# A change to a kernel

A Trainium2 kernel in raw Bass. Each change is traced through the code before it is run; then its result is given, and at the end why.

## The inputs

From the reference program:

~~~python
kernel_name = 'mk_decoder_preln_d1_seqx_r4_6d44ad'
~~~

The reference program's inputs, by name, type and shape:

~~~text
x: float32 [8, 512, 512]
ctx_1024: float32 [8, 64, 256]
mask_BxS2_bf1: bool [8, 64]
L0_attn_Wq: float32 [16, 512, 32]
L0_attn_bq: float32 [16, 32]
L0_attn_Wk: float32 [16, 512, 32]
L0_attn_bk: float32 [16, 32]
L0_attn_Wv: float32 [16, 512, 32]
L0_attn_bv: float32 [16, 32]
L0_attn_Wo: float32 [512, 512]
L0_attn_bo: float32 [512]
L0_xattn_Wq: float32 [512, 2048]
L0_xattn_Wk: float32 [256, 1024]
L0_xattn_Wv: float32 [256, 1024]
L0_xattn_Wo: float32 [2048, 512]
L0_ffn_A: float32 [8, 64, 512]
L0_ffn_Bw: float32 [8, 512, 64]
L0_ffn_Wg: float32 [8, 512]
~~~

## The kernel

This version passes the check below. Parts that the changes do not touch are left out, as marked.

~~~python
import concourse.bass as bass
from concourse import mybir
from concourse.alu_op_type import AluOpType as ALU
from contextlib import ExitStack
F32 = mybir.dt.float32
F32R = mybir.dt.float32r
F16 = mybir.dt.float16
BF16 = mybir.dt.bfloat16
U8 = mybir.dt.uint8
ACT = mybir.ActivationFunctionType
AX = mybir.AxisListType.X
P = 128
B, T, D = 8, 512, 512
TT = T // P
KT = D // P
H, HD = 16, D // 16
QUADS = H * HD // P
HQ = H // QUADS
XH, XG, XD = 16, 8, 128
S = 64
DC = 256
CT = DC // P
E, R = 8, 64
# ... lines 24 to 26 left out
def raw(ap):
    return ap.bitcast(F32)
def product(nc, out, lhs, rhs, start, stop):
    pairs = [(lhs[0], rhs[0]), (lhs[0], rhs[1]), (lhs[1], rhs[0])]
    for n, (a, b) in enumerate(pairs):
        last = nc.tensor.matmul(out, a, b, start=start and n == 0, stop=stop and n == 2)
    return last
def wait_all(engine, *waits):
    values = [v if isinstance(v, int) else engine.snap(v) for _, v in waits]
    for (sem, _), v in zip(waits, values):
        engine.wait_ge(sem, v)
def cross_products(nc, w_group, ctx_t, m_dram, vw_dram, w_self, self_split):
# ... lines 39 to 42 left out
    USES, BANKS = 2 + HH * KT + BP * HH, 6
    assert USES % BANKS == 0
    BS = B * S
    with ExitStack() as ctx:
        def sb(name, shape, dt):
            return ctx.enter_context(nc.sbuf_tensor("c_" + name, shape, dt))
        def sem(name):
            return ctx.enter_context(nc.semaphore("c_" + name))
# ... lines 51 to 53 left out
        w_hi, w_lo = (sb(f"w_{n}", [P, 2, COLS], F32R) for n in ("hi", "lo"))
# ... lines 55 to 59 left out
        bank = [ctx.enter_context(nc.psum_tensor(f"c_bank{n}", [P, 512], F32)) for n in range(BANKS)]
# ... lines 61 to 151 left out
        def _(dve):
            dve.wait_ge(ctx_hi_ready, 1)
            nc.vector.tensor_tensor(c_lo[:, :, :], c_raw[:, :, :], raw(c_hi[:, :, :]), ALU.subtract).then_inc(ctx_lo_ready, 1)
            def group(n, par):
                for kv in range(2):
                    dve.wait_ge(kv_hi_ready, n * 2 + kv + 1)
                    nc.vector.scalar_tensor_tensor(kv_lo[:, par, kv, :], bank[kv][:, :], XD ** -0.5 if kv == 0 else 1.0,
                                                   raw(kv_hi[:, par, kv, :]), ALU.mult, ALU.subtract)\
                        .then_inc(kv_lo_ready, 1)
                dve.wait_ge(m_stored, n * 16 + 16)
                for u in range(3, 2 + HH * KT, 2):
                    h, t = divmod(u - 2, KT)
                    dve.wait_ge(bank_full, n * USES + u + 1)
                    nc.vector.tensor_copy(m_out[:, :, t, h, :], bank[u % BANKS][:, :].rearrange("p (b s) -> p b s", b=B))\
                        .then_inc(m_by_dve, 1)
                dve.wait_ge(vw_stored, n * 64 + 64)
                for u in range(3 + HH * KT, USES, 2):
                    bp, h = divmod(u - 2 - HH * KT, HH)
                    dve.wait_ge(bank_full, n * USES + u + 1)
                    nc.vector.tensor_copy(vw_out[:, bp, h, :], bank[u % BANKS][:, :]).then_inc(vw_by_dve, 1)
            def split_self(k):
                dve.wait_ge(ws_hi_ready, 2 * k + 2)
                nc.vector.scalar_tensor_tensor(ws_lo[:, k, 0:D], ws_raw[:, k, 0:D], HD ** -0.5, raw(ws_hi[:, k, 0:D]),
                                               ALU.mult, ALU.subtract).then_inc(ws_lo_ready, 1)
                nc.vector.tensor_tensor(ws_lo[:, k, D:], ws_raw[:, k, D:], raw(ws_hi[:, k, D:]), ALU.subtract).then_inc(ws_lo_ready, 1)
            with dve.Fori(0, XG // 2 - 1) as i:
# ... lines 178 to 186 left out
        def _(pe):
            pe.wait_ge(ctx_lo_ready, 1)
            def group(n, par, first):
                pe.wait_ge(w_lo_ready, n + 1)
                def drained(u):
                    before, m = (u - BANKS, n) if u >= BANKS else (u - BANKS + USES, n - 1)
                    if u < BANKS and first:
                        return
                    if before < 2:
                        pe.wait_ge(kv_lo_ready, m * 2 + before + 1)
                    elif before < 2 + HH * KT:
                        pe.wait_ge((m_by_act, m_by_dve)[before % 2], m * 4 + (before - 2) // 2 + 1)
                    else:
                        pe.wait_ge((vw_by_act, vw_by_dve)[before % 2], m * 4 + (before - 2 - HH * KT) // 2 + 1)
                for kv, kind in enumerate("kv"):
                    drained(kv)
                    for t in range(CT):
                        last = product(nc, bank[kv][:, :], [wslice(w, par, kind)[:, t, :] for w in (w_hi, w_lo)],
                                       [c[:, t, :] for c in (c_hi, c_lo)], t == 0, t == CT - 1)
                    last.then_inc(bank_full, 1)
                pe.wait_ge(kv_lo_ready, n * 2 + 1)
                for u in range(2, 2 + HH * KT):
                    h, t = divmod(u - 2, KT)
                    drained(u)
                    product(nc, bank[u % BANKS][:, :], [wslice(w, par, "q")[:, h, t * P:(t + 1) * P] for w in (w_hi, w_lo)],
                            [k[:, par, 0, :] for k in (kv_hi, kv_lo)], True, True).then_inc(bank_full, 1)
                pe.wait_ge(kv_lo_ready, n * 2 + 2)
                for u in range(2 + HH * KT, USES):
                    bp, h = divmod(u - 2 - HH * KT, HH)
                    drained(u)
                    product(nc, bank[u % BANKS][:, :], [v[:, par, 1, bp * P:(bp + 1) * P] for v in (kv_hi, kv_lo)],
                            [wslice(w, par, "o")[:, h, :] for w in (w_hi, w_lo)], True, True).then_inc(bank_full, 1)
            group(0, 0, True)
            group(1, 1, False)
            with pe.Fori(1, XG // 2) as i:
                group(i * 2, 0, False)
                group(i * 2 + 1, 1, False)
def units_of_batch():
    out = []
    for q in range(QUADS):
        for i in range(TT):
            step = max(1, TT // (i + 1)) if i < 2 else 1
            step = min(step, HQ)
# ... lines 230 to 260 stand in the diff
    ENDS = [q * TT + i if heads[-1] == HQ - 1 else None for q, i, heads in UNITS]
    with ExitStack() as ctx:
        def sb(name, shape, dt):
            return ctx.enter_context(nc.sbuf_tensor("a_" + name, shape, dt))
        def pb(name):
            return ctx.enter_context(nc.psum_tensor("a_" + name, [P, 512], F32))
        def sem(name):
            return ctx.enter_context(nc.semaphore("a_" + name))
        w_hi, w_lo = self_split
        bias = sb("bias", [P, 3, QUADS], F32)
        bias_q = sb("bias_q", [P, QUADS], F32)
        bo_all = sb("bo_all", [P, D], F32)
        ident = sb("ident", [P, P], F32)
# ... lines 274 to 277 left out
        x_in = sb("x_in", [P, TT, D], F32)
        x_res = sb("x_res", [P, TT, D], F32)
        stats = sb("stats", [P, TT, 6], F32)
        moments = sb("moments", [P, TT, 2], F32)
        beat = sb("beat", [P, TT], F32)
        var_eps = sb("var_eps", [P, TT], F32)
        rstd = sb("rstd", [P, TT], F32)
# ... lines 285 to 291 stand in the diff
        v = sb("v", [P, TT, H, 3, HD], BF16)
        neg_max = sb("neg_max", [P, GROUPS * HQ], F32)
        sums = sb("sums", [P, GROUPS * HQ], F32)
        probs = sb("probs", [P, 2, T], F32)
        pt_hi, pt_lo = (sb(f"pt_{n}", [P, 2, T], F16) for n in ("hi", "lo"))
        y_sum = sb("y_sum", [P, 2, P], F32)
        y_rec = sb("y_rec", [P, 2, HQ], F32)
        y = sb("y", [P, TT, D], F32)
        gemm = [pb(f"gemm{n}") for n in range(2)]
        score = [pb(f"score{n}") for n in range(2)]
# ... lines 302 to 308 stand in the diff
        qk_hi_ready = sem("qk_hi_ready")
        stacked = [sem(f"stacked{n}") for n in range(2)]
        v1_ready, v2_ready, v_ready = sem("v1_ready"), sem("v2_ready"), sem("v_ready")
        score_full, max_ready, probs_ready = sem("score_full"), sem("max_ready"), sem("probs_ready")
        turned_full, pt_hi_ready, pt_ready = sem("turned_full"), sem("pt_hi_ready"), sem("pt_ready")
        y_full, y_summed, y_ready = sem("y_full"), sem("y_summed"), sem("y_ready")
        yt_hi_ready = sem("yt_hi_ready")
# ... lines 316 to 371 stand in the diff
            nc.gpsimd.memset(ident[:, :], 0.0).then_inc(consts_pool, 1)
            nc.gpsimd.memset(causal[:, :], 0.0).then_inc(consts_pool, 1)
            nc.gpsimd.memset(minus_half[:, :], -0.5).then_inc(consts_pool, 1)
            pool.wait_ge(consts_pool, 3)
            nc.gpsimd.affine_select(out=ident[:, :], in_=ident[:, :], compare_op=ALU.not_equal, fill=1.0,
                                    base=0, pattern=[[-1, P]], channel_multiplier=1).then_inc(consts_pool, 1)
            nc.gpsimd.affine_select(out=causal[:, :], in_=causal[:, :], compare_op=ALU.is_ge, fill=MASKED,
                                    base=0, pattern=[[-1, P]], channel_multiplier=1).then_inc(consts_pool, 1)
            pool.wait_ge(small_loaded, 32)
# ... lines 381 to 417 stand in the diff
                elif kind == "yt":
# ... lines 419 to 477 stand in the diff
            dve.wait_ge(consts_pool, 5)
            nc.vector.tensor_copy(ident_bf[:, :], ident[:, :]).then_inc(consts_ready, 1)
            nc.vector.tensor_copy(causal_bf[:, :], causal[:, :]).then_inc(consts_ready, 1)
            dve.wait_ge(small_loaded, 32)
            nc.vector.tensor_scalar(bias_q[:, :], bias[:, 0, :], HD ** -0.5, None, ALU.mult).then_inc(consts_ready, 1)
            dve.wait_ge(consts_ready, 3)
            def ln_stats(b, t):
                dve.wait_ge(x_loaded, b * 16 + 16)
                nc.vector.bn_stats(stats[:, t, :], x_in[:, t, :]).then_inc(stats_ready, 1)
            def ln_moments(b, t):
                dve.wait_ge(stats_ready, b * TT + t + 1)
                nc.vector.memset(beat[:, t:t + 1], 0.0).then_inc(moments_ready, 1)
                nc.vector.bn_aggr(moments[:, t, :], stats[:, t, :]).then_inc(moments_ready, 1)
            def ln_variance(b):
                dve.wait_ge(moments_ready, 2 * (b * TT + TT))
                nc.vector.tensor_scalar(var_eps[:, :], moments[:, :, 1], EPS, None, ALU.add).then_inc(var_ready, 1)
            def ln_normalise(b, t):
# ... lines 495 to 505 stand in the diff
                    ins = nc.vector.scalar_tensor_tensor(yt_lo[:, n, :], bank[:, :], bias[:, 2, n:n + 1], raw(yt_hi[:, n, :]),
# ... lines 507 to 523 stand in the diff
            def row_max(b, n):
                q, i, heads = UNITS[n]
                width, k = (i + 1) * P, len(heads)
                c = (q * TT + i) * HQ + heads[0]
# ... lines 528 to 583 stand in the diff
                ln_moments(0, t)
# ... lines 585 to 608 stand in the diff
                        last = nc.tensor.transpose(out[:, t * P:(t + 1) * P], (xn if kind == "xt" else y)[:, t, n * P:(n + 1) * P],
# ... lines 610 to 628 stand in the diff
                    pe.wait_ge(stacked[q % 2], (b * 2 + q // 2 + 1) * STACK_DMAS)
                width = (i + 1) * P
                st = stack[q % 2]
                for k, j in enumerate(heads):
                    at = k * width
                    nc.tensor.matmul(score[n % 2][:, at:at + width], st[:, 0, j, i * P:(i + 1) * P], st[:, 1, j, 0:width],
                                     start=True, stop=False)
# ... lines 636 to 697 stand in the diff
    PAIRS = HS // P
    MW = XG * KT * 2 * S
    assert MW == XG * D
    def neighbour(b, t, d):
        bb, tt = b + (t + d) // TT, (t + d) % TT
        if isinstance(b, int) and not 0 <= bb < B:
            return None
        return bb, tt, bb * TT + tt
    with ExitStack() as ctx:
        def sb(name, shape, dt):
            return ctx.enter_context(nc.sbuf_tensor("b_" + name, shape, dt))
        def pb(name, shape=(P, 512)):
            return ctx.enter_context(nc.psum_tensor("b_" + name, list(shape), F32))
        def sem(name):
            return ctx.enter_context(nc.semaphore("b_" + name))
# ... lines 713 to 719 left out
        ident = sb("ident", [P, P], F32)
# ... lines 721 to 723 left out
        mask_u8 = sb("mask_u8", [P, B * S], U8)
        mask_f = sb("mask_f", [P, B * S], F32)
        mask_add = sb("mask_add", [P, B, S], BF16)
        any_key = sb("any_key", [P, B], F32)
# ... lines 728 to 734 left out
        row_max = sb("row_max", [P, XH], F32)
# ... lines 736 to 738 left out
        probs = sb("probs", [P, XH, S], F32)
        pt_hi, pt_lo = (sb(f"pt_{n}", [P, PAIRS, P], F32R) for n in ("hi", "lo"))
# ... lines 741 to 751 left out
        turn = [pb(f"turn{n}") for n in range(2)]
        score = pb("score", (P, 2, 512))
# ... lines 754 to 759 left out
        MC = MW // M_CHUNKS
# ... lines 761 to 767 left out
        xn_ready = {k: sem(f"xn{k}_ready") for k in (2, 3)}
# ... lines 769 to 771 left out
        pt_full, pt_hi_ready, pt_ready = sem("pt_full"), sem("pt_hi_ready"), sem("pt_ready")
        score_full, max_ready, shifted, exp_ready = sem("score_full"), sem("max_ready"), sem("shifted"), sem("exp_ready")
        sum_ready, inv_ready, scale_ready, probs_ready = sem("sum_ready"), sem("inv_ready"), sem("scale_ready"), sem("probs_ready")
# ... lines 775 to 780 left out
        def run(engine, step, before=None):
# ... lines 782 to 1149 left out
    x1_dram = nc.dram_tensor("x1_dram", [B, T, D], F32, kind="Internal").ap()
# ... lines 1151 to 1162 left out
    heads = [np.asarray(w).transpose(1, 0, 2).reshape(D, H * HD) for w in (L0_attn_Wq, L0_attn_Wk, L0_attn_Wv)]
# ... lines 1164 to 1183 left out
~~~

## The check

Each version is built for the chip and then run in the instruction-level simulator with its race detector on. The run must end, and the outputs must be finite and agree with the reference within bounds. A version can fail by a data race, a semaphore race, a deadlock, NaN or inf, wrong values, a read of memory that it has not written, or a refusal by the build. The simulator fills memory that was never written with NaN and refuses most reads of bytes that still belong to an earlier tile.

## Change 1, to the kernel above

~~~diff
--- before.py
+++ after.py
@@ -230,31 +230,27 @@
             for j in range(0, HQ, step):
                 out.append((q, i, list(range(j, j + step))))
     return out
-def products_beside(more):
-    def at(quad, m):
-        return quad * NU // QUADS + m
-    NU = len(units_of_batch())
-    steps = [[] for _ in range(NU)]
-    def qk(quad, part, first):
-        for k in range(KT):
-            steps[first + k].append(("qk", 2 * quad + part, k))
-    for quad in range(2):
-        qk(quad + 2, 0, at(quad, 0))
-        qk(quad + 2, 1, at(quad, KT))
-    if more:
-        for k in range(KT):
-            steps[at(2, k)].append(("xt", k, None))
-        qk(0, 0, at(2, KT))
-        qk(0, 1, at(2, 2 * KT))
-        qk(1, 0, at(3, 1))
-        qk(1, 1, at(3, KT + 2))
-    steps[at(3, KT + 1)].append(("yt", 0, None))
-    steps[at(3, 10)].append(("yt", 1, None))
-    return steps
+STEPS = {"xt": 1, "yt": 1, "qk": KT, "v": 2 * KT, "o": KT}
+def beside_units(uses):
+    units = len(units_of_batch()) // 2
+    passes = {"xt": 4, "yt": 4, "qk": 3, "v": 1.5, "o": 3}
+    steps = [(kind, n, k) for kind, n in uses for k in range(STEPS[kind])]
+    out, done, total = [[] for _ in range(units)], 0, sum(passes[kind] for kind, _, _ in steps)
+    unit, completed = 0, -1
+    for kind, n, k in steps:
+        unit = max(unit, int(done / total * (units - 1)))
+        if k == STEPS[kind] - 1:
+            unit = max(unit, completed + 1)
+            completed = unit
+        out[unit].append((kind, n, k))
+        done += passes[kind]
+    assert not out[-1]
+    return out
 def self_attention(nc, x, self_split, bias_self, bo, x1_dram):
     UNITS = units_of_batch()
     NU = len(UNITS)
     PQ = NU // QUADS
+    HU = NU // 2
     GROUPS = QUADS * TT
     V3 = 3 * HD
     WQ, WK, WV, WO = (n * D for n in range(4))
@@ -285,7 +281,7 @@
         xn = sb("xn", [P, TT, D], F32)
         xt_hi, xt_lo = (sb(f"xt_{n}", [P, KT, T], F32R) for n in ("hi", "lo"))
         yt_hi, yt_lo = (sb(f"yt_{n}", [P, QUADS, T], F32R) for n in ("hi", "lo"))
-        qk = sb("qk", [P, 4, T], F32R)
+        qk = [sb(f"qk{n}", [P, 4, T], F32R) for n in range(2)]
         Q_LO, Q_HI, K_HI, K_LO = range(4)
         stack = [sb(f"stack{n}", [3 * HD, 2, HQ, T], F32R) for n in range(2)]
         v_rest = sb("v_rest", [P, 2, D], F32)
@@ -302,7 +298,7 @@
         turned = [pb(f"turned{n}") for n in range(2)]
         out_y = [pb(f"out_y{n}") for n in range(2)]
         small_loaded, consts_pool, consts_ready = sem("small_loaded"), sem("consts_pool"), sem("consts_ready")
-        x_loaded, x_res_ready = sem("x_loaded"), sem("x_res_ready")
+        x_loaded, x_res_loaded, x_res_ready = sem("x_loaded"), sem("x_res_loaded"), sem("x_res_ready")
         var_ready, rstd_ready, xn_ready = sem("var_ready"), sem("rstd_ready"), sem("xn_ready")
         gemm_full, gemm_drained = sem("gemm_full"), sem("gemm_drained")
         xt_hi_ready = sem("xt_hi_ready")
@@ -316,56 +312,93 @@
         x1_stored = sem("x1_stored")
         stats_ready, moments_ready = sem("stats_ready"), sem("moments_ready")
         block = ctx.enter_context(nc.Block())
-        BESIDE = {more: products_beside(more) for more in (True, False)}
-        FIRST_USES = [("xt", k) for k in range(KT)] + [("qk", 0), ("qk", 1)] + [("v", t) for t in range(TT)] + [("qk", 2), ("qk", 3)]
-        USES = {more: [(kind, n) for steps in BESIDE[more] for kind, n, k in steps if k in (None, KT - 1)]
-                + [("yt", 2)] + ([("v", t) for t in range(TT)] if more else []) + [("yt", 3)] + [("o", t) for t in range(TT)]
-                for more in (True, False)}
-        G_ALL = len(USES[True])
-        assert G_ALL % 2 == 0 and len(FIRST_USES) % 2 == 0
-        def use_of(b, more, kind, n):
-            if b is None:
-                u = FIRST_USES.index((kind, n))
-                return u, gemm[u % 2]
-            u = USES[more].index((kind, n))
-            return b * G_ALL + len(FIRST_USES) + u, gemm[u % 2]
+        LATE = ([("xt", k) for k in range(KT)] + [("yt", 0), ("yt", 1), ("qk", 0), ("qk", 1), ("v", 0), ("v", 1),
+                                                  ("yt", 2), ("qk", 2), ("qk", 3)])
+        EARLY = [("v", 2), ("v", 3), ("yt", 3), ("qk", 4), ("qk", 5)] + [("o", t) for t in range(TT)] + [("qk", 6), ("qk", 7)]
+        AHEAD = [("xt", k) for k in range(KT)] + [("qk", 0), ("qk", 1), ("v", 0), ("v", 1), ("qk", 2), ("qk", 3)]
+        late, early = beside_units(LATE), beside_units(EARLY)
+        def only(steps, wanted):
+            return [[step for step in unit if wanted(step[0])] for unit in steps]
+        BESIDE = {"first": only(early, lambda kind: kind not in ("yt", "o")), "late": late, "early": early,
+                  "last": only(late, lambda kind: kind == "yt")}
+        def completed(steps):
+            return [(kind, n) for unit in steps for kind, n, k in unit if k == STEPS[kind] - 1]
+        USES = {"first": AHEAD + completed(BESIDE["first"]), "loop": completed(late) + completed(early),
+                "last": completed(BESIDE["last"]) + [("yt", 3)] + [("o", t) for t in range(TT)]}
+        FIRST, G_ALL = len(USES["first"]), len(USES["loop"])
+        assert G_ALL % 2 == 0 and FIRST % 2 == 0
+        for steps in (late, early):
+            ends = [m for m, unit in enumerate(steps) for kind, n, k in unit if kind == "qk" and n % 2 and k == KT - 1]
+            assert all(m + 1 + 2 >= (j + 1) * PQ - 1 for j, m in enumerate(ends))
+        def use_of(it, kind, n):
+            table = "first" if it is None else "last" if isinstance(it, int) and it == B - 1 else "loop"
+            u = USES[table].index((kind, n))
+            return (u if it is None else it * G_ALL + FIRST + u), gemm[u % 2]
         def drained(use):
             return use + 3
+        def values(u, part):
+            half, pair = divmod(u, 2)
+            return v[:, pair * 2:pair * 2 + 2, half * H // 2:(half + 1) * H // 2, part, :]
+        def rest(u):
+            return v_rest[:, u % 2, :].rearrange("p (t h d) -> p t h d", t=2, d=HD)
+        def next_batch(it):
+            return 0 if it is None else it + 1
+        def unit_at(b, n):
+            d = -1 if n < 0 else n // NU
+            if isinstance(b, int) and not 0 <= b + d < B:
+                return None
+            return b + d, n - d * NU
+        def halves(engine, half):
+            half(0, 0, None, BESIDE["first"], True)
+            with engine.Fori(0, B - 2) as b:
+                half(b, HU, b, BESIDE["late"], True)
+                half(b + 1, 0, b, BESIDE["early"], True)
+            half(B - 2, HU, B - 2, BESIDE["late"], False)
+            half(B - 1, 0, B - 2, BESIDE["early"], False)
+            half(B - 1, HU, B - 1, BESIDE["last"], False)
         STACK_DMAS = 16 * 3 * HQ
         @block.sync
         def _(sp):
             def load_x(b):
                 sp.dma_start(x_in[:, :, :], x[bass.ds(b, 1)].rearrange("b (t p) c -> p (b t) c", p=P)).then_inc(x_loaded, 16)
-            def stack_quad(b, q, it, more):
-                sp.wait_ge(gemm_drained, drained(use_of(it, more, "qk", 2 * q + 1)[0]))
+            def stack_quad(b, q, it):
+                sp.wait_ge(gemm_drained, drained(use_of(it, "qk", 2 * q + 1)[0]))
                 st = stack[q % 2]
                 for j in range(HQ):
                     rows = slice(j * HD, (j + 1) * HD)
                     for r, (of_q, of_k) in enumerate([(Q_HI, K_HI), (Q_HI, K_LO), (Q_LO, K_HI)]):
                         sp.dma_start(raw(st[r * HD:(r + 1) * HD, :, j, :]),
-                                     raw(qk[rows, of_q:of_k + 1:of_k - of_q, :])).then_inc(stacked[q % 2], 16)
-            def batch(b, more):
-                if more:
-                    wait_all(sp, (xn_ready, (b + 1) * TT), (x_res_ready, b + 1))
-                    load_x(b + 1)
-                for q in range(2, QUADS):
-                    stack_quad(b, q, b, more)
-                if more:
-                    for q in range(2):
-                        stack_quad(b + 1, q, b, more)
+                                     raw(qk[q % 2][rows, of_q:of_k + 1:of_k - of_q, :])).then_inc(stacked[q % 2], 16)
+            def store_x1(it):
                 for t in range(TT):
-                    sp.wait_ge(gemm_drained, drained(use_of(b, more, "o", t)[0]))
-                    sp.dma_start(x1_dram[bass.ds(b, 1), t * P:(t + 1) * P, :].rearrange("b p c -> p (b c)"),
+                    sp.wait_ge(gemm_drained, drained(use_of(it, "o", t)[0]))
+                    sp.dma_start(x1_dram[bass.ds(it, 1), t * P:(t + 1) * P, :].rearrange("b p c -> p (b c)"),
                                  x_res[:, t, :]).then_inc(x1_stored, 16)
+            def half(b, n0, it, beside, more):
+                if n0:
+                    if more:
+                        sp.wait_ge(xn_ready, (b + 2) * TT)
+                        load_x(b + 2)
+                    sp.wait_ge(x1_stored, b * TT * 16 + 16)
+                    sp.dma_start(x_res[:, :, :], x[bass.ds(b, 1)].rearrange("b (t p) c -> p (b t) c", p=P)).then_inc(x_res_loaded, 16)
+                    if not (isinstance(b, int) and b == B - 1):
+                        stack_quad(b + 1, 0, it)
+                        stack_quad(b + 1, 1, it)
+                else:
+                    stack_quad(b, 2, it)
+                    if it is not None:
+                        store_x1(it)
+                    stack_quad(b, 3, it)
             load_x(0)
             sp.dma_start(bias[:, :, :], bias_self).then_inc(small_loaded, 16)
             sp.dma_start(bo_all[:, :], bo.to_broadcast([P, D])).then_inc(small_loaded, 16)
             sp.sem_inc(x1_stored, 16)
-            for q in range(2):
-                stack_quad(0, q, None, True)
-            with sp.Fori(0, B - 1) as b:
-                batch(b, True)
-            batch(B - 1, False)
+            sp.wait_ge(xn_ready, TT)
+            load_x(1)
+            stack_quad(0, 0, None)
+            stack_quad(0, 1, None)
+            halves(sp, half)
+            store_x1(B - 1)
             sp.wait_ge(x1_stored, B * TT * 16 + 16)
         @block.gpsimd
         def _(pool):
@@ -381,37 +414,38 @@
             def reciprocal_deviation(b):
                 pool.wait_ge(var_ready, b + 1)
                 nc.gpsimd.tensor_tensor(rstd[:, :], var_eps[:, :], minus_half[:, :], ALU.pow).then_inc(rstd_ready, 1)
-            def values_third(b):
-                for t in range(TT):
-                    pool.wait_ge(v2_ready, b * TT + t + 1)
-                    nc.gpsimd.tensor_tensor(v[:, t, :, 2, :], v_rest[:, t % 2, :].rearrange("p (h d) -> p h d", h=H),
-                                            v[:, t, :, 1, :], ALU.subtract).then_inc(v_ready, 1)
-            def batch(b, more):
-                pool.wait_ge(x1_stored, b * TT * 16 + 16)
-                pool.wait_ge(x_loaded, b * 16 + 16)
-                nc.gpsimd.tensor_tensor(x_res[:, :, :], x_in[:, :, :], bo_all[:, :].unsqueeze(1).to_broadcast([P, TT, D]),
-                                        ALU.add).then_inc(x_res_ready, 1)
-                for g in range(GROUPS):
+            def values_third(b, u):
+                pool.wait_ge(v2_ready, b * 4 + u + 1)
+                nc.gpsimd.tensor_tensor(values(u, 2), rest(u), values(u, 1), ALU.subtract).then_inc(v_ready, 1)
+            def half(b, n0, it, beside, more):
+                g0 = GROUPS // 2 if n0 else 0
+                for g in range(g0, g0 + GROUPS // 2):
                     q, i = divmod(g, TT)
-                    if g == TT + 2 and more:
-                        reciprocal_deviation(b + 1)
                     pool.wait_ge(y_summed, b * GROUPS + g + 1)
                     nc.gpsimd.tensor_tensor(y[:, i, q * P:(q + 1) * P].rearrange("p (h d) -> p h d", h=HQ),
                                             y_sum[:, g % 2, :].rearrange("p (h d) -> p h d", h=HQ),
                                             y_rec[:, g % 2, :].unsqueeze(2).to_broadcast([P, HQ, HD]),
                                             ALU.mult).then_inc(y_ready, 1)
-                if more:
-                    values_third(b + 1)
+                    if g == 1:
+                        values_third(b, 2)
+                        values_third(b, 3)
+                    if g == 2 and more:
+                        reciprocal_deviation(b + 1)
+                    if g == 2 * TT + 2:
+                        pool.wait_ge(x_res_loaded, b * 16 + 16)
+                        nc.gpsimd.tensor_tensor(x_res[:, :, :], x_res[:, :, :], bo_all[:, :].unsqueeze(1).to_broadcast([P, TT, D]),
+                                                ALU.add).then_inc(x_res_ready, 1)
+                    if g in (3 * TT + 1, 3 * TT + 2) and not (isinstance(b, int) and b == B - 1):
+                        values_third(b + 1, g - 3 * TT - 1)
             reciprocal_deviation(0)
-            values_third(0)
-            with pool.Fori(0, B - 1) as b:
-                batch(b, True)
-            batch(B - 1, False)
+            values_third(0, 0)
+            values_third(0, 1)
+            halves(pool, half)
         @block.scalar
         def _(act):
             act.wait_ge(consts_ready, 3)
-            def high_part(it, more, kind, n):
-                use, bank = use_of(it, more, kind, n)
+            def high_part(it, kind, n):
+                use, bank = use_of(it, kind, n)
                 act.wait_ge(gemm_full, use + 1)
                 if kind == "xt":
                     nc.scalar.activation(xt_hi[:, n, :], bank[:, :], ACT.Copy).then_inc(xt_hi_ready, 1)
@@ -419,59 +453,49 @@
                     nc.scalar.activation(yt_hi[:, n, :], bank[:, :], ACT.Identity, bias=bias[:, 2, n:n + 1]).then_inc(yt_hi_ready, 1)
                 elif kind == "qk":
                     q, part = divmod(n, 2)
-                    b = 0 if it is None else it + 1 if q < 2 else it
-                    if part == 0 and not (it is None and q == 0):
-                        before = b * 2 + (q - 1) // 2
-                        act.wait_ge(stacked[(q - 1) % 2], (before + 1) * STACK_DMAS)
-                    nc.scalar.activation(qk[:, (Q_HI, K_HI)[part], :], bank[:, :], ACT.Identity,
+                    b = next_batch(it)
+                    if part == 0 and not (it is None and q < 2):
+                        act.wait_ge(stacked[q % 2], (b * 2 + q // 2) * STACK_DMAS)
+                    nc.scalar.activation(qk[q % 2][:, (Q_HI, K_HI)[part], :], bank[:, :], ACT.Identity,
                                          bias=bias_q[:, q:q + 1] if part == 0 else bias[:, 1, q:q + 1]).then_inc(qk_hi_ready, 1)
-                else:
-                    nc.scalar.activation(v[:, n, :, 0, :], bank[:, :].rearrange("p (h d) -> p h d", h=H), ACT.Copy).then_inc(v1_ready, 1)
-            def values(it):
-                for t in range(TT + 1):
-                    if t < TT:
-                        high_part(it, True, "v", t)
-                    if t:
-                        act.wait_ge(gemm_drained, drained(use_of(it, True, "v", t - 1)[0]))
-                        nc.scalar.activation(v[:, t - 1, :, 1, :], v_rest[:, (t - 1) % 2, :].rearrange("p (h d) -> p h d", h=H),
-                                             ACT.Copy).then_inc(v2_ready, 1)
-            def batch(b, more):
-                def exps(n):
-                    q, i, heads = UNITS[n]
-                    width = (i + 1) * P
-                    act.wait_ge(max_ready, b * NU + n + 1)
-                    for k, j in enumerate(heads):
-                        c = (q * TT + i) * HQ + j
-                        ins = nc.scalar.activation(probs[:, n % 2, k * width:(k + 1) * width],
-                                                   score[n % 2][:, k * width:(k + 1) * width], ACT.Exp,
-                                                   bias=neg_max[:, c:c + 1], accum_out=sums[:, c:c + 1])
-                    ins.then_inc(probs_ready, 1)
-                def probs_hi(n):
-                    q, i, heads = UNITS[n]
-                    width = (i + 1) * P * len(heads)
-                    act.wait_ge(turned_full, b * NU + n + 1)
-                    nc.scalar.activation(pt_hi[:, n % 2, 0:width], turned[n % 2][:, 0:width], ACT.Copy).then_inc(pt_hi_ready, 1)
-                for n in range(NU):
-                    exps(n)
-                    if n:
-                        probs_hi(n - 1)
-                        for kind, m, k in BESIDE[more][n - 1]:
-                            if k in (None, KT - 1):
-                                high_part(b, more, kind, m)
-                probs_hi(NU - 1)
-                high_part(b, more, "yt", 1)
-                high_part(b, more, "yt", 2)
-                if more:
-                    values(b)
-                high_part(b, more, "yt", 3)
-            for kind, n in FIRST_USES:
-                if kind != "v":
-                    high_part(None, True, kind, n)
-                elif n == 0:
-                    values(None)
-            with act.Fori(0, B - 1) as b:
-                batch(b, True)
-            batch(B - 1, False)
+                elif kind == "v":
+                    nc.scalar.activation(values(n, 0), bank[:, :].rearrange("p (t h d) -> p t h d", t=2, d=HD),
+                                         ACT.Copy).then_inc(v1_ready, 1)
+            def values_second(it, n):
+                act.wait_ge(gemm_drained, drained(use_of(it, "v", n)[0]))
+                nc.scalar.activation(values(n, 1), rest(n), ACT.Copy).then_inc(v2_ready, 1)
+            def exps(b, n):
+                q, i, heads = UNITS[n]
+                width = (i + 1) * P
+                act.wait_ge(max_ready, b * NU + n + 1)
+                for k, j in enumerate(heads):
+                    c = (q * TT + i) * HQ + j
+                    ins = nc.scalar.activation(probs[:, n % 2, k * width:(k + 1) * width],
+                                               score[n % 2][:, k * width:(k + 1) * width], ACT.Exp,
+                                               bias=neg_max[:, c:c + 1], accum_out=sums[:, c:c + 1])
+                ins.then_inc(probs_ready, 1)
+            def probs_hi(b, n):
+                q, i, heads = UNITS[n]
+                width = (i + 1) * P * len(heads)
+                act.wait_ge(turned_full, b * NU + n + 1)
+                nc.scalar.activation(pt_hi[:, n % 2, 0:width], turned[n % 2][:, 0:width], ACT.Copy).then_inc(pt_hi_ready, 1)
+            def half(b, n0, it, beside, more):
+                for m in range(HU):
+                    exps(b, n0 + m)
+                    if unit_at(b, n0 + m - 1):
+                        probs_hi(*unit_at(b, n0 + m - 1))
+                    for kind, n in completed(beside[max(0, m - 1):m]):
+                        high_part(it, kind, n)
+                    for kind, n in completed(beside[max(0, m - 2):max(0, m - 1)]):
+                        if kind == "v":
+                            values_second(it, n)
+            for kind, n in AHEAD:
+                high_part(None, kind, n)
+                if kind == "v":
+                    values_second(None, n)
+            halves(act, half)
+            probs_hi(B - 1, NU - 1)
+            high_part(B - 1, "yt", 3)
         @block.vector
         def _(dve):
             dve.sem_inc(gemm_drained, 2)
@@ -495,11 +519,11 @@
                 dve.wait_ge(rstd_ready, b + 1)
                 nc.vector.tensor_scalar(xn[:, t, :], x_in[:, t, :], moments[:, t, 0:1], rstd[:, t:t + 1],
                                         ALU.subtract, ALU.mult).then_inc(xn_ready, 1)
-            def low_part(it, more, kind, n):
-                use, bank = use_of(it, more, kind, n)
-                ahead = 0 if it is None else it + 1
+            def low_part(it, kind, n):
+                use, bank = use_of(it, kind, n)
+                b = next_batch(it)
                 if kind == "xt":
-                    dve.wait_ge(xt_hi_ready, ahead * KT + n + 1)
+                    dve.wait_ge(xt_hi_ready, b * KT + n + 1)
                     ins = nc.vector.tensor_tensor(xt_lo[:, n, :], bank[:, :], raw(xt_hi[:, n, :]), ALU.subtract)
                 elif kind == "yt":
                     dve.wait_ge(yt_hi_ready, it * QUADS + n + 1)
@@ -507,17 +531,19 @@
                                                          ALU.add, ALU.subtract)
                 elif kind == "qk":
                     q, part = divmod(n, 2)
-                    dve.wait_ge(qk_hi_ready, ((ahead if q < 2 else it) * QUADS + q) * 2 + part + 1)
-                    ins = nc.vector.scalar_tensor_tensor(qk[:, (Q_LO, K_LO)[part], :], bank[:, :],
+                    dve.wait_ge(qk_hi_ready, (b * QUADS + q) * 2 + part + 1)
+                    ins = nc.vector.scalar_tensor_tensor(qk[q % 2][:, (Q_LO, K_LO)[part], :], bank[:, :],
                                                          bias_q[:, q:q + 1] if part == 0 else bias[:, 1, q:q + 1],
-                                                         raw(qk[:, (Q_HI, K_HI)[part], :]), ALU.add, ALU.subtract)
+                                                         raw(qk[q % 2][:, (Q_HI, K_HI)[part], :]), ALU.add, ALU.subtract)
                 elif kind == "v":
-                    dve.wait_ge(v1_ready, ahead * TT + n + 1)
-                    if n >= 2:
-                        dve.wait_ge(v_ready, ahead * TT + n - 1)
-                    ins = nc.vector.tensor_tensor(v_rest[:, n % 2, :].rearrange("p (h d) -> p h d", h=H),
-                                                  bank[:, :].rearrange("p (h d) -> p h d", h=H), v[:, n, :, 0, :], ALU.subtract)
+                    dve.wait_ge(v1_ready, b * 4 + n + 1)
+                    if not (it is None and n < 2):
+                        dve.wait_ge(v_ready, b * 4 + n - 1)
+                    ins = nc.vector.tensor_tensor(rest(n), bank[:, :].rearrange("p (t h d) -> p t h d", t=2, d=HD),
+                                                  values(n, 0), ALU.subtract)
                 else:
+                    if n == 0:
+                        dve.wait_ge(x_res_ready, it + 1)
                     dve.wait_ge(gemm_full, use + 1)
                     ins = nc.vector.tensor_tensor(x_res[:, n, :], bank[:, :], x_res[:, n, :], ALU.add)
                 ins.then_inc(gemm_drained, 1)
@@ -528,56 +554,41 @@
                 dve.wait_ge(score_full, b * NU + n + 1)
                 nc.vector.tensor_reduce(neg_max[:, c:c + k], score[n % 2][:, 0:k * width].rearrange("p (h s) -> p h s", h=k),
                                         AX, ALU.max, negate=True).then_inc(max_ready, 1)
-            def batch(b, more):
-                def probs_lo(n):
-                    q, i, heads = UNITS[n]
-                    width = (i + 1) * P * len(heads)
-                    dve.wait_ge(pt_hi_ready, b * NU + n + 1)
-                    nc.vector.tensor_tensor(pt_lo[:, n % 2, 0:width], turned[n % 2][:, 0:width], pt_hi[:, n % 2, 0:width],
-                                            ALU.subtract).then_inc(pt_ready, 1)
-                def outputs(g):
-                    dve.wait_ge(y_full, b * GROUPS + g + 1)
-                    if g >= 2:
-                        dve.wait_ge(y_ready, b * GROUPS + g - 1)
-                    nc.vector.reciprocal(y_rec[:, g % 2, :], sums[:, g * HQ:(g + 1) * HQ])
-                    nc.vector.tensor_reduce(y_sum[:, g % 2, :].rearrange("p (h d) -> p h d", h=HQ),
-                                            out_y[g % 2][:, 0:HQ * V3].rearrange("p (h k d) -> p h d k", h=HQ, k=3),
-                                            AX, ALU.add).then_inc(y_summed, 1)
-                for n in range(NU):
-                    q, m = divmod(n, PQ)
-                    if n + 2 < NU:
-                        row_max(b, n + 2)
-                    if n >= 2 and ENDS[n - 2] is not None:
-                        outputs(ENDS[n - 2])
-                    probs_lo(n)
-                    for kind, u, k in BESIDE[more][n - 1] if n else []:
-                        if k in (None, KT - 1):
-                            low_part(b, more, kind, u)
-                    if more and q == 1:
-                        if m < TT:
-                            ln_stats(b + 1, m)
-                        if 0 < m <= TT:
-                            ln_moments(b + 1, m - 1)
-                        if m == TT + 1:
+            def probs_lo(b, n):
+                q, i, heads = UNITS[n]
+                width = (i + 1) * P * len(heads)
+                dve.wait_ge(pt_hi_ready, b * NU + n + 1)
+                nc.vector.tensor_tensor(pt_lo[:, n % 2, 0:width], turned[n % 2][:, 0:width], pt_hi[:, n % 2, 0:width],
+                                        ALU.subtract).then_inc(pt_ready, 1)
+            def outputs(b, n):
+                g = ENDS[n]
+                if g is None:
+                    return
+                dve.wait_ge(y_full, b * GROUPS + g + 1)
+                if not (isinstance(b, int) and b == 0 and g < 2):
+                    dve.wait_ge(y_ready, b * GROUPS + g - 1)
+                nc.vector.reciprocal(y_rec[:, g % 2, :], sums[:, g * HQ:(g + 1) * HQ])
+                nc.vector.tensor_reduce(y_sum[:, g % 2, :].rearrange("p (h d) -> p h d", h=HQ),
+                                        out_y[g % 2][:, 0:HQ * V3].rearrange("p (h k d) -> p h d k", h=HQ, k=3),
+                                        AX, ALU.add).then_inc(y_summed, 1)
+            def half(b, n0, it, beside, more):
+                for m in range(HU):
+                    if unit_at(b, n0 + m + 2):
+                        row_max(*unit_at(b, n0 + m + 2))
+                    if unit_at(b, n0 + m - 2):
+                        outputs(*unit_at(b, n0 + m - 2))
+                    probs_lo(b, n0 + m)
+                    for kind, n in completed(beside[max(0, m - 1):m]):
+                        low_part(it, kind, n)
+                    if n0 == 0 and more:
+                        if TT <= m < 2 * TT:
+                            ln_stats(b + 1, m - TT)
+                        if TT < m <= 2 * TT:
+                            ln_moments(b + 1, m - 1 - TT)
+                        if m == 2 * TT + 1:
                             ln_variance(b + 1)
-                        if m >= PQ - TT:
-                            ln_normalise(b + 1, m - (PQ - TT))
-                low_part(b, more, "yt", 1)
-                for n in (NU - 2, NU - 1):
-                    if n == NU - 1:
-                        low_part(b, more, "yt", 2)
-                    if ENDS[n] is not None:
-                        outputs(ENDS[n])
-                if more:
-                    for t in range(TT):
-                        low_part(b, more, "v", t)
-                low_part(b, more, "yt", 3)
-                if more:
-                    row_max(b + 1, 0)
-                    row_max(b + 1, 1)
-                dve.wait_ge(x_res_ready, b + 1)
-                for t in range(TT):
-                    low_part(b, more, "o", t)
+                        if m >= HU - TT:
+                            ln_normalise(b + 1, m - (HU - TT))
             for t in range(TT):
                 ln_stats(0, t)
             for t in range(TT):
@@ -585,24 +596,28 @@
             ln_variance(0)
             for t in range(TT):
                 ln_normalise(0, t)
-            for kind, n in FIRST_USES:
-                low_part(None, True, kind, n)
+            for use in AHEAD:
+                low_part(None, *use)
             row_max(0, 0)
             row_max(0, 1)
-            with dve.Fori(0, B - 1) as b:
-                batch(b, True)
-            batch(B - 1, False)
+            halves(dve, half)
+            for n in (NU - 2, NU - 1):
+                outputs(B - 1, n)
+            low_part(B - 1, "yt", 3)
+            for t in range(TT):
+                low_part(B - 1, "o", t)
         @block.tensor
         def _(pe):
             pe.wait_ge(consts_ready, 3)
-            def step_of_product(it, more, kind, n, k):
-                use, out = use_of(it, more, kind, n)
-                b = 0 if it is None else it
-                if k in (None, 0):
-                    if kind == "xt" and it is not None:
-                        pe.wait_ge(xn_ready, (it + 2) * TT)
+            def step_of_product(it, kind, n, k):
+                use, out = use_of(it, kind, n)
+                if k == 0:
+                    if kind == "xt":
+                        pe.wait_ge(xn_ready, (next_batch(it) + 1) * TT)
                     if kind == "yt":
-                        pe.wait_ge(y_ready, b * GROUPS + (n + 1) * TT)
+                        pe.wait_ge(y_ready, it * GROUPS + (n + 1) * TT)
+                    if (kind, n) == ("o", 0):
+                        pe.wait_ge(gemm_drained, drained(use_of(it, "yt", QUADS - 1)[0]))
                     pe.wait_ge(gemm_drained, drained(use - 2))
                 if kind in ("xt", "yt"):
                     for t in range(TT):
@@ -610,19 +625,24 @@
                                                    ident[:, :])
                 elif kind == "qk":
                     if n == 0:
-                        pe.wait_ge(gemm_drained, drained(use_of(it, more, "xt", k)[0]))
+                        pe.wait_ge(gemm_drained, drained(use_of(it, "xt", k)[0]))
                     col = (WQ, WK)[n % 2] + n // 2 * P
                     last = product(nc, out[:, :], [w[:, k, col:col + P] for w in (w_hi, w_lo)],
                                    [xt[:, k, :] for xt in (xt_hi, xt_lo)], k == 0, k == KT - 1)
+                elif kind == "v":
+                    half, pair = divmod(n, 2)
+                    t, k4 = divmod(k, KT)
+                    col, tok = WV + half * D // 2, (pair * 2 + t) * P
+                    last = product(nc, out[:, t * D // 2:(t + 1) * D // 2], [xt[:, k4, tok:tok + P] for xt in (xt_hi, xt_lo)],
+                                   [w[:, k4, col:col + D // 2] for w in (w_hi, w_lo)], k4 == 0, k4 == KT - 1)
                 else:
-                    col, tokens = (WV, (xt_hi, xt_lo)) if kind == "v" else (WO, (yt_hi, yt_lo))
-                    last = product(nc, out[:, :], [xt[:, k, n * P:(n + 1) * P] for xt in tokens],
-                                   [w[:, k, col:col + D] for w in (w_hi, w_lo)], k == 0, k == KT - 1)
-                if k in (None, KT - 1):
+                    last = product(nc, out[:, :], [yt[:, k, n * P:(n + 1) * P] for yt in (yt_hi, yt_lo)],
+                                   [w[:, k, WO:WO + D] for w in (w_hi, w_lo)], k == 0, k == KT - 1)
+                if k == STEPS[kind] - 1:
                     last.then_inc(gemm_full, 1)
-            def whole_product(it, more, kind, n):
-                for k in [None] if kind in ("xt", "yt") else range(KT):
-                    step_of_product(it, more, kind, n, k)
+            def whole_product(it, kind, n):
+                for k in range(STEPS[kind]):
+                    step_of_product(it, kind, n, k)
             def scores(b, n):
                 q, i, heads = UNITS[n]
                 if n % PQ == 0:
@@ -636,62 +656,51 @@
                     last = nc.tensor.matmul(score[n % 2][:, at + i * P:at + width], ident_bf[:, :], causal_bf[:, :],
                                             start=False, stop=True)
                 last.then_inc(score_full, 1)
-            def batch(b, more):
-                def turn(n):
-                    q, i, heads = UNITS[n]
-                    pe.wait_ge(probs_ready, b * NU + n + 1)
-                    for c in range((i + 1) * len(heads)):
-                        last = nc.tensor.transpose(turned[n % 2][:, c * P:(c + 1) * P], probs[:, n % 2, c * P:(c + 1) * P],
-                                                   ident[:, :])
-                    last.then_inc(turned_full, 1)
-                def weigh(n):
-                    q, i, heads = UNITS[n]
-                    g = q * TT + i
-                    pe.wait_ge(pt_ready, b * NU + n + 1)
-                    if heads[0] == 0:
-                        if g >= 2:
-                            pe.wait_ge(y_summed, b * GROUPS + g - 1)
-                        if q == 0:
-                            pe.wait_ge(v_ready, b * TT + i + 1)
-                    for k, j in enumerate(heads):
-                        at = j * V3
-                        for s in range(i + 1):
-                            c = (k * (i + 1) + s) * P
-                            val = v[:, s, q * HQ + j, :, :].rearrange("p k d -> p (k d)")
-                            nc.tensor.matmul(out_y[g % 2][:, at:at + V3], pt_hi[:, n % 2, c:c + P], val,
-                                             start=s == 0, stop=False)
-                            last = nc.tensor.matmul(out_y[g % 2][:, at:at + 2 * HD], pt_lo[:, n % 2, c:c + P], val[:, 0:2 * HD],
-                                                    start=False, stop=s == i)
-                    if ENDS[n] is not None:
-                        last.then_inc(y_full, 1)
-                for n in range(NU):
-                    turn(n)
-                    if n + 2 < NU:
-                        scores(b, n + 2)
-                    for step in BESIDE[more][n]:
-                        step_of_product(b, more, *step)
-                    if n:
-                        weigh(n - 1)
-                whole_product(b, more, "yt", 2)
-                weigh(NU - 1)
-                if more:
-                    for t in range(TT):
-                        whole_product(b, more, "v", t)
-                whole_product(b, more, "yt", 3)
-                if more:
-                    scores(b + 1, 0)
-                    scores(b + 1, 1)
-                pe.wait_ge(gemm_drained, drained(use_of(b, more, "yt", 3)[0]))
-                for t in range(TT):
-                    whole_product(b, more, "o", t)
-            pe.wait_ge(xn_ready, TT)
-            for use in FIRST_USES:
-                whole_product(None, True, *use)
+            def turn(b, n):
+                q, i, heads = UNITS[n]
+                pe.wait_ge(probs_ready, b * NU + n + 1)
+                for c in range((i + 1) * len(heads)):
+                    last = nc.tensor.transpose(turned[n % 2][:, c * P:(c + 1) * P], probs[:, n % 2, c * P:(c + 1) * P],
+                                               ident[:, :])
+                last.then_inc(turned_full, 1)
+            def weigh(b, n):
+                q, i, heads = UNITS[n]
+                g = q * TT + i
+                pe.wait_ge(pt_ready, b * NU + n + 1)
+                if heads[0] == 0:
+                    if not (isinstance(b, int) and b == 0 and g < 2):
+                        pe.wait_ge(y_summed, b * GROUPS + g - 1)
+                    if q % 2 == 0 and i % 2 == 0:
+                        pe.wait_ge(v_ready, b * 4 + q + i // 2 + 1)
+                for k, j in enumerate(heads):
+                    at = j * V3
+                    for s in range(i + 1):
+                        c = (k * (i + 1) + s) * P
+                        val = v[:, s, q * HQ + j, :, :].rearrange("p k d -> p (k d)")
+                        nc.tensor.matmul(out_y[g % 2][:, at:at + V3], pt_hi[:, n % 2, c:c + P], val,
+                                         start=s == 0, stop=False)
+                        last = nc.tensor.matmul(out_y[g % 2][:, at:at + 2 * HD], pt_lo[:, n % 2, c:c + P], val[:, 0:2 * HD],
+                                                start=False, stop=s == i)
+                if ENDS[n] is not None:
+                    last.then_inc(y_full, 1)
+            def half(b, n0, it, beside, more):
+                for m in range(HU):
+                    turn(b, n0 + m)
+                    if unit_at(b, n0 + m + 2):
+                        scores(*unit_at(b, n0 + m + 2))
+                    for step in beside[m]:
+                        step_of_product(it, *step)
+                    if unit_at(b, n0 + m - 1):
+                        weigh(*unit_at(b, n0 + m - 1))
+            for use in AHEAD:
+                whole_product(None, *use)
             scores(0, 0)
             scores(0, 1)
-            with pe.Fori(0, B - 1) as b:
-                batch(b, True)
-            batch(B - 1, False)
+            halves(pe, half)
+            weigh(B - 1, NU - 1)
+            whole_product(B - 1, "yt", 3)
+            for t in range(TT):
+                whole_product(B - 1, "o", t)
 def cross_attention_and_experts(nc, x1_dram, m_dram, vw_dram, mask, w_experts, w_gate, out):
     HS = XH * S
     HALF = XG // 2
~~~

### Trace

1. Hunks in order.
- `products_beside` becomes `beside_units`, and `HU` is new.
- `qk` becomes a list of two tiles.
- `x_res_loaded` is new.
- The use tables and `use_of` are rewritten, and `values`, `rest`, `unit_at` and `halves` are new.
- SP: loads, stacks and stores are reordered, and `x_res` is now loaded by DMA.
- Pool: the bias add works in place, and `values_third` and the deviation move.
- ACT, DVE and PE: `batch` becomes `half`, and `v` is cut into four units (head half × tile pair).

2. Constants: HQ=4, TT=KT=QUADS=4. Units per quad are 1+2+4+4, so PQ=11, NU=44, HU=22, GROUPS=16.
- LATE passes sum to 100. Completion units: xt 0,1,2,3; yt0 4; yt1 5; qk0 6; qk1 9; v0 12; v1 14; yt2 15; qk2 17; qk3 20.
- EARLY passes sum to 124. Completion units: v2 1; v3 3; yt3 4; qk4 6; qk5 8; o 10,12,14,16; qk6 18; qk7 20.
- Unit 21 is empty in both, so `assert not out[-1]` holds.
- The PQ assert reads 12>=10, 23>=21, 11>=10, 23>=21.
- FIRST=10+6=16 and G_ALL=13+11=24, both even.

3. Are use numbers continuous? Trips it=0..5 run in the loop, and it=6 is written out with the "loop" table. So it=7 starts at 7·24+16, which is where the "last" table begins. The start `dve.sem_inc(gemm_drained, 2)` makes `drained(-2)`=1 pass. Each `completed(beside[max(0, m - 1):m])` covers units 0..20 once. `values_second` lags two units, and v ends no later than 14, so none is dropped.

4. Can PE and DVE block each other on a gemm bank? Say use U-2 ends in unit e. Completions are in distinct units, so U starts at e+1 or later, after PE has issued `turn(e+1)` and `scores(e+3)`. DVE drains U-2 in trip e+1, needing of PE and ACT no more than those plus ACT's `probs_hi(e+1)`. ACT reaches it after `exps(e+2)`, whose maximum DVE took in trip e. ACT's `values_second` waits on a drain of an earlier DVE trip. No cycle.

5. May DMA overwrite `stack[q % 2]` while scores read it? SP waits only for the drain of qk 2q+1.
- Early qk5 ends in unit 8, when PE has issued scores to unit 10, the last of quad 0.
- Late qk1 ends in 9, with scores to 11 issued.
- The ends in 20 cover through 22, past the needed 21.
- DVE's `row_max` in trip m+1 waits for `score_full` of unit m+3 before `low_part`, so the score reads complete before the drain that releases the DMA.

The source `qk[q % 2]` is protected by `act.wait_ge(stacked[q % 2], (b * 2 + q // 2) * STACK_DMAS)`. For q=2, b=0 this is one full fill of 192. Only q=0 and q=1 of the first pass skip it, on fresh tiles.

6. Does PE wait for a stack that SP cannot deliver? Scores of quad 2 start in early trip 20, with qk5 drained in 9. Quad 3 starts in late trip 9, with qk7 drained in early 21. Next quad 0 starts in late 20, with qk1 drained in 10. Next quad 1 starts in early 9, with qk3 drained in late 21. SP's order, stack 2, store o, stack 3, follows the EARLY order.

7. The v path.
- Unit u covers heads of half u//2 and tiles of pair u%2. `weigh` waits `b * 4 + q + i // 2 + 1` at q=0,2 and i=0,2, giving 1,2,3,4, which matches.
- Is v2 of the next batch written before quad 3's last `weigh`? That one, unit 43, runs in early trip 0, after the partial v2 steps; v2 completes in unit 1. PE matmuls complete in program order, so `gemm_full` for v2 covers the read.
- v0 overwrites heads of quads 0 and 1 in late trip 13; their last `weigh` is late trip 0.
- `v_rest` slots: DVE waits `v_ready` of b*4+n-1, which means unit n-2 is finished by pool.

8. Pool cycles? At g=1 it waits for v3's second part, ACT trip 5, while y_summed for g=1 came from DVE trip 4. DVE needs g=1's `y_ready` only at g=3, trip 12. At g=2 it waits `var_ready`, DVE trip 9; `rstd_ready` is used from 18. At g=13 it waits v0's second part, ACT late trip 14, before DVE's g=13 in trip 15. None closes.

9. PSUM: in "v", two column groups of 256 share a gemm bank, and both use `start` at k4==0. The second clears the bank's bits, not its data. Since `t, k4 = divmod(k, KT)` finishes t=0 before t=1 begins, the Trainium skill's PSUM warning about groups open at once does not apply. Width 256 is legal, and each operand of `values` has three free dims.

10. `x_in` and `x_res`. `load_x(b+2)` follows `xn_ready` (b+2)·4, and pool no longer reads `x_in`. The `x_res` load waits x1_stored b·64+16, which is every store through b-1 plus the initial 16. Pool waits `x_res_loaded`, and DVE's o waits `x_res_ready` it+1. Stores follow each o drain. For b=7 the load still occurs, the stacks are skipped, and `store_x1(B - 1)` ends it.

11. xt, yt, y. New xt writes follow the xt0 transposes, which PE issues after qk7, the last reader. yt3 waits 16 groups of its batch, with quad 3's columns not rewritten until the next late half. o0 waits the drain of yt3, which counts yt0..2 too. At the end, `weigh`, yt3 and o follow the loop, with matching `probs_hi`, `outputs` and drains.

12. Batch edges: `unit_at(0,-1)` and `unit_at(7,44)` return None. In `outputs` and `weigh` the skipped waits are only b=0 and g<2. Symbolic b with g=0 gives (b+1)·16-1, meaning group 14 done.

13. Space. `qk` grows by 8192 bytes. Large tiles: split weights 65536 (KT×4D×4×2, shape inferred), x_in, x_res, xn and y 32768, xt and yt 32768, qk 16384, stack 32768, v and v_rest 16384, probs and pt 8192, making 204800. Small printed ones: bo 2048, ident 512, y_sum 1024, neg_max and sums 512, bias, statistics and y_rec 272, making 4368. Lines 274 to 277 are left out; their names suggest about 1040. The sum is near 210208 against about 212,800 usable with the SBUF page's 16 KiB of DMA scratch; the printed lines do not show this kernel's scratch size. On that figure it fits by about 2.6 KB if nothing else is live, which the printed lines cannot fully show.

14. Weighing: no race, cycle or wrong index was found. The riskiest new access is the DMA into `stack[q % 2]` after qk5, closed by `row_max(*unit_at(b, n0 + m + 2))` ahead of `low_part`. The space margin is the remaining doubt. The forecast is that the version passes.

Verdict before the run: it passes the check (chance of passing: 84 in 100).

### Result

The version passed the check.

## Why change 1 passed

A near version failed with a data race:

~~~text
PsumBankConflict: PSUM bank conflict (core 0): PE WRITE(a_gemm0) and the earlier DVE READ(a_gemm0) both use PSUM bank 0, partitions 0-31, and nothing orders them: the earlier instruction is DVE instruction #308 and engine PE is only synchronized with DVE instructions through #302.
[cut]
~~~

From that version to this one:

~~~diff
--- before.py
+++ after.py
@@ -619,6 +619,5 @@
                     if (kind, n) == ("o", 0):
                         pe.wait_ge(gemm_drained, drained(use_of(it, "yt", QUADS - 1)[0]))
-                    else:
-                        pe.wait_ge(gemm_drained, drained(use - 2))
+                    pe.wait_ge(gemm_drained, drained(use - 2))
                 if kind in ("xt", "yt"):
                     for t in range(TT):
~~~

The tightest place is the reuse of the two `gemm` banks by the first output product. In the new loop table `("o", 0)` is entry 18 and writes `gemm[0]`. Its predecessor there is entry 16, `("qk", 4)`. `("yt", 3)` is entry 15, so the wait for `yt` 3 does not cover entry 16. The line that does is the unconditional `pe.wait_ge(gemm_drained, drained(use - 2))`.

The near version put that line under `else:`, so `("o", 0)` waited only for `yt` 3. The message fits: nothing orders PE's write of `a_gemm0` after the read by DVE instruction #308, and PE is synchronized only through #302. The message does not name the kind, but only `("o", 0)` lost the wait, and entry 16 is the only earlier DVE read of `gemm[0]` that the wait for `yt` 3 leaves open, so the reader is DVE's `low_part` of `("qk", 4)`. In the old tables `yt` 3 stood directly before `("o", 0)`, so its drain also covered `use - 2`, and the old code waited for both.

The rule is the PSUM page's: two engines on one bank and quadrant at once collide, so PE must wait for the reader. That page says the chip raises `PSUM_COLLISION`; a chip run of the near version is not run.

With the line in place the wait adds no cycle: use U starts in unit e+1 or later, and DVE drains U-2 in trip e+1.

The trace in hindsight. Step 4 decided most: recounted, use U starts after `turn(e+1)` and `scores(e+3)`, so the bank waits close no cycle. It took those waits for granted, though. Step 11 says "o0 waits the drain of yt3" and never sets entry 18 against entry 16, so the bank hazard that the near version shows was not closed by its line. The completion units in step 2 recount correctly. Step 13 rested on left-out lines 274 to 277 and an inferred weight shape; the result settles that the kernel builds.

To carry over. When a change reorders the uses of rotating PSUM banks, recompute for each use which earlier use held its bank, and check that the wait before the write covers that use's drain; a wait kept for another operand may cover it only in the old order.
